# A change to a kernel

A Trainium2 kernel in raw Bass. Each change is traced through the code before it is run; then its result is given, and at the end why.

## The inputs

From the reference program:

~~~python
kernel_name = 'mk_xattn_ffn_d1_seqx_r2_2a6144'
~~~

The reference program's inputs, by name, type and shape:

~~~text
x: float32 [1, 4096, 512]
ctx_1024: float32 [1, 3202, 512]
L0_xattn_Wk: float32 [512, 512]
L0_xattn_Wv: float32 [512, 512]
L0_xattn_bv: float32 [512]
L0_xattn_Wq: float32 [512, 512]
L0_xattn_bq: float32 [512]
L0_xattn_Wo: float32 [512, 512]
L0_xattn_bo: float32 [512]
L0_ffn_w_router: float32 [512, 16]
L0_ffn_w_fc: float32 [16, 512, 256]
L0_ffn_w_gate: float32 [16, 512, 256]
L0_ffn_w_proj: float32 [16, 256, 512]
~~~

## The kernel

This version passes the check below. Parts that the changes do not touch are left out, as marked.

~~~python
from contextlib import ExitStack
import concourse.bass as bass
from concourse import mybir
ALU = mybir.AluOpType
ACT = mybir.ActivationFunctionType
AX_X = mybir.AxisListType.X
F32, F16, BF16, I32 = mybir.dt.float32, mybir.dt.float16, mybir.dt.bfloat16, mybir.dt.int32
P = 128
EPS = 1e-5
XN_S = 2.0 ** 10
W_S = 2.0 ** 10
CTX_S = 2.0 ** 7
Q_S = 2.0 ** 7
# ... lines 14 to 16 left out
def three_passes(pe, out, stationary, moving, first, last):
    s_hi, s_lo = stationary
    m_hi, m_lo = moving
    pe.matmul(out, s_hi, m_hi, start=first, stop=False)
    pe.matmul(out, s_hi, m_lo, start=False, stop=False)
    return pe.matmul(out, s_lo, m_hi, start=False, stop=last)
def build(nc, x, ctx_in, Wk, Wv, bv, Wq, bq, Wo, bo, w_router, w_fc, w_gate, w_proj, out):
    _, T, D = x.shape
    S = ctx_in.shape[1]
    E, _, H = w_fc.shape
    KT = D // P
    NT = T // P
    G4 = 4
    NG = NT // G4
    NK = S // P
    TAIL = S - NK * P
    CAP = 2 * T // E
# ... lines 34 to 36 left out
    ctx2 = ctx_in.rearrange("a s d -> (a s) d")
    out_t = out.rearrange("a (n p) d -> (a n) p d", p=P)
    q_dram = nc.dram_tensor("q_dram", [NT, KT, P, 2 * P], F16, kind="Internal").ap()
    x1_dram = nc.dram_tensor("x1_dram", [NT, P, D], F32, kind="Internal").ap()
    rows_dram = nc.dram_tensor("rows_dram", [T, 2 * D], F16, kind="Internal").ap()
    TW = 16
    tbl_dram = nc.dram_tensor("tbl_dram", [2 * E * CAP, TW], F32, kind="Internal").ap()
    eo_dram = nc.dram_tensor("eo_dram", [E * CAP, D], F32, kind="Internal").ap()
    with ExitStack() as whole:
        def sem(name):
            return whole.enter_context(nc.semaphore(name))
        def sb(name, shape, dt, ctx=whole):
            return ctx.enter_context(nc.sbuf_tensor(name, shape, dt))
        ident = sb("ident", [P, P], F32)
# ... lines 51 to 53 left out
        bo_row = sb("bo_row", [P, D], F32)
# ... lines 55 to 60 left out
        s_const = sem("s_const")
        with ExitStack() as attn:
# ... lines 63 to 69 stand in the diff
    return nc
def setup(nc, v):
    sb, sem = v["sb"], v["sem"]
    x_t, ctx2, q_dram, tbl_dram, TW = (v[n] for n in ("x_t", "ctx2", "q_dram", "tbl_dram", "TW"))
# ... lines 74 to 80 stand in the diff
        c_raw = sb("c_raw", [P, 3, D], F32, c)
        xnT = sb("xnT", [P, 2, KT, 2, G4 * P], F16, c)
# ... lines 83 to 105 stand in the diff
        s_x = [sem(f"s_x{i}") for i in range(G4)]
        s_c = [sem(f"s_c{i}") for i in range(3)]
        s_tail = sem("s_tail")
        s_zero = sem("s_zero")
# ... lines 110 to 116 left out
        xT_lo = sem("xT_lo")
# ... lines 118 to 123 stand in the diff
        qb_pe = sem("qb_pe")
        qb_ready = sem("qb_ready")
        q_f_ready = sem("q_f_ready")
# ... lines 127 to 129 left out
        wo_pe = sem("wo_pe")
        wo_sb = sem("wo_sb")
        bvb = sem("bvb")
        bo_pe = sem("bo_pe")
# ... lines 134 to 140 stand in the diff
            @block.sync
            def _(sp):
                def load_x(n, k):
# ... lines 144 to 153 stand in the diff
                    sp.wait_ge(q_hi, G4 * g + k + 1)
                    sp.wait_ge(q_lo, G4 * g + k + 1)
                    sp.dma_start(q_dram[bass.ds(g * G4, G4), k].rearrange("j p c -> p j c"),
# ... lines 157 to 159 left out
                    load_x(n, n % G4)
# ... lines 161 to 180 stand in the diff
                    sp.wait_ge(q_out[i], 16 * NG * 2)
            @block.gpsimd
            def _(pool):
                pool.memset(ident[:], 0.0).then_inc(s_const, 1)
                pool.memset(nhalf[:], -0.5).then_inc(s_const, 1)
                pool.memset(eps_c[:], EPS).then_inc(s_const, 1)
                pool.memset(ones[:], 1.0).then_inc(s_const, 1)
                pool.memset(zrow[:], 0.0).then_inc(s_zr, 1)
# ... lines 189 to 192 left out
                pool.tensor_copy(ident16[:], ident[:]).then_inc(s_const, 1)
# ... lines 194 to 198 left out
                def q_low(g, k):
                    pool.wait_ge(q_hi, G4 * g + k + 1)
                    pool.tensor_tensor(q_st[:, k % 2, :, 1, :], q_f[:, k % 2].rearrange("p (j c) -> p j c", c=P),
                                       q_st[:, k % 2, :, 0, :], ALU.subtract).then_inc(q_lo, 1)
                for n in range(2 * G4):
                    deviation(n)
                def step(g, more_x):
                    for k in range(G4):
                        if more_x:
                            deviation(G4 * (g + 2) + k)
                        q_low(g, k)
# ... lines 210 to 212 left out
                step(NG - 1, False)
            @block.scalar
            def _(act):
# ... lines 216 to 226 stand in the diff
                    act.activation(out, bank[4 + u % 2][:], ACT.Copy, scale=W_S).then_inc(mm_hi, 1)
                def xT_high(g, k, b):
                    act.wait_ge(xT_pe, G4 * g + k + 1)
# ... lines 230 to 283 stand in the diff
                def stats(n, k, s_load):
# ... lines 285 to 288 left out
                def normed(n, k):
                    dve.wait_ge(rstd_ready, n + 1)
                    dve.tensor_scalar(xs[:, k, :], x_raw[:, k, :], mv[:, 0:1], rstd[:],
                                      ALU.subtract, ALU.mult).then_inc(xs_ready, 1)
                def xT_low(g, k, b):
                    dve.wait_ge(xT_hi, G4 * g + k + 1)
                    dve.scalar_tensor_tensor(out=xnT[:, b, :, 1, k * P:(k + 1) * P],
# ... lines 296 to 307 stand in the diff
                                             op0=ALU.mult, op1=ALU.subtract).then_inc(c_lo, 1)
                def q_high(g, k):
                    wait_for(dve, q_out[k % 2], 16 * (2 * g + k // 2))
                    dve.wait_ge(q_f_ready, G4 * g + k + 1)
                    dve.tensor_copy(q_st[:, k % 2, :, 0, :],
                                    q_f[:, k % 2].rearrange("p (j c) -> p j c", c=P)).then_inc(q_hi, 1)
                def product_low(u, out, hi, n_hi):
                    dve.wait_ge(mm_hi, n_hi)
                    dve.scalar_tensor_tensor(out=out, in0=bank[4 + u % 2][:], scalar=W_S, in1=hi,
                                             op0=ALU.mult, op1=ALU.subtract).then_inc(mm_free, 1)
# ... lines 318 to 331 stand in the diff
                            stats(G4 * (g + 2) + k, k, 16 * (g + 3))
                        if more:
# ... lines 334 to 339 stand in the diff
                step(0, 0, True, True)
                with dve.Fori(1, NG - 3, 2) as g:
                    step(g, 1, True, True)
                    step(g + 1, 0, True, True)
                step(NG - 3, 1, True, True)
                step(NG - 2, 0, True, False)
                step(NG - 1, 1, False, False)
# ... lines 347 to 362 stand in the diff
                def xT(g, k):
                    pe.wait_ge(xs_ready, G4 * g + k + 1)
                    if not isinstance(g, int) or G4 * g + k >= 2:
                        pe.wait_ge(xT_lo, G4 * g + k - 1)
                    for t in range(KT):
                        last = pe.transpose(bank[k % 2][:, t * P:(t + 1) * P], xs[:, k, t * P:(t + 1) * P], ident[:])
# ... lines 369 to 375 stand in the diff
                def q_mm(g, k, b):
                    if k == 0:
                        pe.wait_ge(xT_lo, G4 * (g + 1))
                    if k >= 2 or not isinstance(g, int) or g > 0:
                        pe.wait_ge(q_f_ready, G4 * g + k - 1)
                    for t in range(KT):
                        last = three_passes(pe, bank[4 + k % 2][:],
# ... lines 383 to 459 stand in the diff
def attend(nc, v):
    sb, sem = v["sb"], v["sem"]
    x_t, q_dram, x1_dram, rows_dram, w_router = (v[n] for n in ("x_t", "q_dram", "x1_dram", "rows_dram", "w_router"))
# ... lines 463 to 469 stand in the diff
    width = [min(512, S - 512 * c) for c in range(NCH)]
    tiles = [min(4, NK - 4 * b) for b in range(NB)]
    SKIP = float(1 << 20)
    with ExitStack() as c_:
        def buf(name, shape, dt):
            return sb(name, shape, dt, c_)
        qt = buf("qt", [P, KT, 2 * P], F16)
        s_sb = buf("s_sb", [P, S], F32)
        p_sb = buf("p_sb", [P, S], F32)
        pT = buf("pT", [P, NK, 2, P], F16)
        mxc = buf("mxc", [P, NCH], F32)
# ... lines 481 to 492 stand in the diff
        xs2 = buf("xs2", [P, D], F32)
        row16 = buf("row16", [P, 2 * D], F16)
# ... lines 495 to 510 left out
        before = buf("before", [P, P], BF16)
# ... lines 512 to 524 left out
        acc = c_.enter_context(nc.psum_tensor("acc", [P, 512], F32))
        ps_t = c_.enter_context(nc.psum_tensor("ps_t", [P, 512], F32))
        ps_m = c_.enter_context(nc.psum_tensor("ps_m", [P, 512], F32))
# ... lines 528 to 535 left out
        t_pe = sem("t_pe")
# ... lines 537 to 547 stand in the diff
        x1_out = sem("x1_out")
# ... lines 549 to 555 left out
        xT_ev = sem("xT_ev")
# ... lines 557 to 560 left out
        idx_rdy = sem("idx_rdy")
# ... lines 562 to 565 left out
        with nc.Block() as block:
# ... lines 567 to 583 left out
                def step(t, post, more):
                    if more:
                        sp.wait_ge(sc_pe, NCH * (t + 2))
                        load_q(t + 2)
                    if post:
                        store_x1(t - 1)
                        store_rows(t - 1)
                    sp.wait_ge(xb_rdy, t + 1)
                    if more or post:
                        load_x(t + 1)
# ... lines 594 to 640 left out
                def step(t):
                    deviation(t - 1)
                    add_bias(t)
                    scatter(t - 1)
# ... lines 645 to 652 left out
            def _(act):
                def high(t, b):
                    n = tiles[b]
                    act.wait_ge(t_pe, NB * t + b + 1)
                    act.activation(pT[:, 4 * b:4 * b + n, 0, :], pt[b % 2][:, 0:n * P].rearrange("p (j c) -> p j c", c=P),
                                   ACT.Copy).then_inc(pt_hi, 1)
                def exponentials(t):
                    act.wait_ge(bias_rdy, t + 1)
                    if not isinstance(t, int) or t > 0:
                        act.wait_ge(t_pe, NB * t)
# ... lines 663 to 671 stand in the diff
                    act.activation(row16[:, 0:D], xs2[:], ACT.Copy, scale=XN_S).then_inc(xs_hi, 1)
                def xT_copy(t):
                    act.wait_ge(xT_pe2, t + 1)
                    act.activation(xT2[:], ps_t[:].rearrange("p (j c) -> p j c", c=P), ACT.Copy).then_inc(xT_ev, 1)
                def router_sum(t):
                    act.wait_ge(oh_rdy, t + 1)
                    act.activation(rex[:], lg[:], ACT.Exp, bias=negm[:],
# ... lines 679 to 696 stand in the diff
                step(0, False, True)
                step(1, True, True)
# ... lines 699 to 705 stand in the diff
                act.wait_ge(rx_done, NT)
            @block.vector
            def _(dve):
                def evacuate(t, c):
# ... lines 710 to 712 left out
                    dve.tensor_scalar(s_sb[:, 512 * c:512 * c + width[c]], sc[c % 3][:, 0:width[c]], 1.0, None,
                                      ALU.mult, ALU.max, accum_out=mxc[:, c:c + 1]).then_inc(sc_ev, 1)
                def bias(t):
# ... lines 716 to 718 left out
                    dve.tensor_scalar(negb[:], mx[:], -SM / (CTX_S * Q_S), PR_LN * LN2,
# ... lines 720 to 728 stand in the diff
                def low(t, b):
                    n = tiles[b]
                    dve.wait_ge(pt_hi, NB * t + b + 1)
                    if b == NB - 1:
# ... lines 733 to 751 stand in the diff
                    dve.drain()
                    dve.bn_aggr(mv[:], st6[:]).then_inc(mv_rdy, 1)
                def normed(t):
                    dve.wait_ge(rs_rdy, t + 1)
                    dve.tensor_scalar(xs2[:], x1[:], mv[:, 0:1], rstd[:], ALU.subtract, ALU.mult).then_inc(xs_rdy, 1)
                def rows_low(t):
                    dve.wait_ge(xs_hi, t + 1)
                    dve.scalar_tensor_tensor(out=row16[:, D:2 * D], in0=xs2[:], scalar=XN_S, in1=row16[:, 0:D],
                                             op0=ALU.mult, op1=ALU.subtract).then_inc(xs_lo, 1)
# ... lines 761 to 769 left out
                def route(t):
# ... lines 771 to 783 left out
                def place(t):
# ... lines 785 to 795 left out
                    dve.tensor_scalar(ic[:], ib[:], float(CAP), SKIP, ALU.is_ge, ALU.mult)
                    dve.tensor_tensor(ib[:], ib[:], sg[:], ALU.mult)
                    dve.drain()
# ... lines 799 to 830 stand in the diff
                bias(0)
                step(0, False, True)
                step(1, True, True)
# ... lines 834 to 841 stand in the diff
                route(NT - 1)
                place(NT - 1)
                dve.wait_ge(tot_pe, 1)
                dve.tensor_copy(tot1[:], ps_t[:, 0:E]).then_inc(tot_rdy, 1)
            @block.tensor
            def _(pe):
# ... lines 848 to 857 left out
                def transposed(t, b):
                    wait_for(pe, pt_lo, NB * t if b < 2 else NB * t + b - 1)
# ... lines 860 to 864 left out
                    if b == NB - 1:
                        pe.wait_ge(tail_rdy, t + 1)
                        last = pe.transpose(pt[b % 2][0:3 * TAIL, P:2 * P], tail3[:].rearrange("p a k -> p (a k)"), ident[:])
# ... lines 868 to 874 stand in the diff
                        three_passes(pe, acc[:], (pT[:, k, 0, :], pT[:, k, 1, :]), (vv[:, k, 0, :], vv[:, k, 1, :]),
# ... lines 876 to 894 stand in the diff
                        last = pe.transpose(ps_t[:, k * P:(k + 1) * P], xs2[:, k * P:(k + 1) * P], ident[:])
# ... lines 896 to 901 stand in the diff
                def places(t):
                    pe.wait_ge(oh_rdy, t + 1)
                    pe.matmul(ps_m[:, 0:2 * E], before[:], oh[:].rearrange("p k e -> p (k e)"), start=True, stop=False)
                    pe.matmul(ps_m[:, 0:2 * E], ones_b[:], acc_oh[:].rearrange("p k e -> p (k e)"),
                              start=False, stop=True).then_inc(pos_pe, 1)
# ... lines 907 to 929 stand in the diff
                for c in range(NCH):
                    scores(0, c)
                step(0, False, True)
                step(1, True, True)
# ... lines 934 to 941 stand in the diff
                pe.wait_ge(idx_rdy, NT)
                pe.matmul(ps_t[:, 0:E], ones_b[:], acc_oh[:, 0, :], start=True, stop=True).then_inc(tot_pe, 1)
def experts(nc, v):
    sb, sem = v["sb"], v["sem"]
    w_fc, w_gate, w_proj, out_t = (v[n] for n in ("w_fc", "w_gate", "w_proj", "out_t"))
    x1_dram, rows_dram, eo_dram = (v[n] for n in ("x1_dram", "rows_dram", "eo_dram"))
    tbl_dram, TW, T, ident = v["tbl_dram"], v["TW"], v["T"], v["ident"]
    D, KT, NT, E, CAP, H = (v[n] for n in ("D", "KT", "NT", "E", "CAP", "H"))
# ... lines 950 to 954 left out
    with ExitStack() as c_:
        def buf(name, shape, dt):
            return sb(name, shape, dt, c_)
# ... lines 958 to 972 left out
        xT = buf("xTe", [P, KT, 2, CAP], F16)
# ... lines 974 to 1013 left out
        with nc.Block() as block:
# ... lines 1015 to 1032 left out
                def step(e, before, more_gf, more_p):
                    if more_gf:
                        sp.wait_ge(wgl, 2 * (e + 2))
                        load_gf(e + 2)
                    if before:
                        for j in range(J):
                            store(e - 1, j)
                    if more_p:
                        sp.wait_ge(wpl, e + 1)
                        load_p(e + 1)
# ... lines 1043 to 1133 left out
            def _(dve):
# ... lines 1135 to 1211 left out
                with dve.Fori(0, NT // (PER * SETS)) as m:
                    for i in range(SETS):
# ... lines 1214 to 1217 left out
                        for q in range(2):
                            for j in range(PER):
                                y = x1s[:, bass.ds(PER * n + j, 1), :].rearrange("p a d -> p (a d)")
                                last = dve.scalar_tensor_tensor(out=y, in0=got[:, i, 2 * j + q, :],
# ... lines 1222 to 1262 left out
                def step(e, b, before, more):
                    for u in range(4):
                        up(e, u, b)
                    if more:
                        for j in range(J):
                            rows_T(e + 1, j)
                    if before:
                        for j in range(J):
                            down(e - 1, j, 1 - b)
# ... lines 1272 to 1305 left out
~~~

## The check

Each version is built for the chip and then run in the instruction-level simulator with its race detector on. The run must end, and the outputs must be finite and agree with the reference within bounds. A version can fail by a data race, a semaphore race, a deadlock, NaN or inf, wrong values, a read of memory that it has not written, or a refusal by the build. The simulator fills memory that was never written with NaN and refuses most reads of bytes that still belong to an earlier tile. The race detector takes semaphore waits and drains, with what follows from them, as order. Queue order serves between TensorE's matmuls and transposes, except in the row-tile case below; on another engine it does not order a compute instruction's write after an earlier compute instruction's read, whatever the distance. It also counts as data races, when nothing orders them, two engines on one PSUM bank and 32-partition quadrant, reads included; two matmuls from different row tiles of one tiling mode into one bank and quadrant; and two Pool instructions in which different Q7 cores both read or both write the same 16 partitions, the cores being counted from each operand's start partition. A wait on an engine's compute instruction covers its earlier compute instructions. Most reads of SBUF or PSUM bytes last written under another tensor's name are refused, padding included.

## Change 1, to the kernel above

~~~diff
--- before.py
+++ after.py
@@ -63,7 +63,6 @@
             kT = sb("kT", [P, KT, 2, S], F16, attn)
             vv = sb("vv", [P, NK, 2, D], F16, attn)
             v_tail = sb("v_tail", [3 * TAIL, D], F16, attn)
-            g_w = sb("g_w", [P, KT, 2, D], F16, attn)
             setup(nc, locals())
             attend(nc, locals())
         experts(nc, locals())
@@ -74,7 +73,7 @@
     Wk, Wv, bv, Wq, bq, Wo, bo = (v[n] for n in ("Wk", "Wv", "bv", "Wq", "bq", "Wo", "bo"))
     D, S, KT, NT, G4, NG, NK, TAIL, E, CAP = (v[n] for n in ("D", "S", "KT", "NT", "G4", "NG", "NK", "TAIL", "E", "CAP"))
     ident, ident16, nhalf, eps_c, bo_row, s_const = (v[n] for n in ("ident", "ident16", "nhalf", "eps_c", "bo_row", "s_const"))
-    kT, vv, v_tail, g_w = v["kT"], v["vv"], v["v_tail"], v["g_w"]
+    kT, vv, v_tail = v["kT"], v["vv"], v["v_tail"]
     with ExitStack() as c:
         x_raw = sb("x_raw", [P, G4, D], F32, c)
         xs = sb("xs", [P, G4, D], F32, c)
@@ -83,23 +82,26 @@
         q_f = sb("q_f", [P, 2, G4 * P], F32, c)
         q_st = sb("q_st", [P, 2, G4, 2, P], F16, c)
         m_w = sb("m_w", [P, KT, 2, D], F16, c)
+        g_w = sb("g_w", [P, KT, 2, D], F16, c)
         w_a = sb("w_a", [P, KT, D], F32, c)
         w_b = sb("w_b", [P, KT, D], F32, c)
+        w_c = sb("w_c", [P, KT, D], F32, c)
         woT = sb("woT", [P, KT, D], F32, c)
         bq_c = sb("bq_c", [P, KT], F32, c)
         bv_c = sb("bv_c", [P, KT], F32, c)
         bo_1 = sb("bo_1", [1, D], F32, c)
         ones = sb("ones", [P, P], F32, c)
-        bv_b = sb("bv_b", [P, KT, P], F32, c)
+        bv_b = q_f[:, 0, :].rearrange("p (k c) -> p k c", c=P)
         qb = sb("qb", [P, KT], F32, c)
         st6 = sb("st6", [P, 6], F32, c)
         mv = sb("mv", [P, 2], F32, c)
         var_e = sb("var_e", [P, 1], F32, c)
         rstd = sb("rstd", [P, 1], F32, c)
-        zrow = sb("zrow", [P, E * CAP * TW // P], F32, c)
-        tail_f = sb("tail_f", [3 * TAIL, D], F32, c)
-        tail_hi = sb("tail_hi", [3 * TAIL, D], F16, c)
-        tail_lo = sb("tail_lo", [3 * TAIL, D], F16, c)
+        ZW = E * CAP * TW // P // 4
+        zrow = sb("zrow", [P, ZW], F32, c)
+        tail_f = sb("tail_f", [TAIL, D], F32, c)
+        tail_hi = sb("tail_hi", [TAIL, D], F16, c)
+        tail_lo = sb("tail_lo", [TAIL, D], F16, c)
         bank = [c.enter_context(nc.psum_tensor(f"bank{i}", [P, 512], F32)) for i in range(8)]
         s_w = [sem(f"s_w{i}") for i in range(4)]
         s_b = sem("s_b")
@@ -118,6 +120,9 @@
         c_pe = sem("c_pe")
         c_hi = sem("c_hi")
         c_lo = sem("c_lo")
+        v_pe = sem("v_pe")
+        v_hi = sem("v_hi")
+        v_lo = sem("v_lo")
         mm_pe = sem("mm_pe")
         mm_hi = sem("mm_hi")
         mm_free = sem("mm_free")
@@ -134,7 +139,7 @@
         bo_done = sem("bo_done")
         tail_step = sem("tail_step")
         kt_pe = sem("kt_pe")
-        kt_hi = sem("kt_hi")
+        kt_hi, kt_lo = sem("kt_hi"), sem("kt_lo")
         s_vt = sem("s_vt")
         w_free = sem("w_free")
         with nc.Block() as block:
@@ -144,10 +149,13 @@
                     sp.dma_start(x_raw[:, k, :], x_t[n, :, :]).then_inc(s_x[k], 16)
                 def load_c(n, j):
                     sp.dma_start(c_raw[:, j, :], ctx2[bass.ds(n * P, P), :]).then_inc(s_c[j], 16)
-                sp.dma_start(w_a[:], Wq.rearrange("(k p) d -> p k d", p=P)).then_inc(s_w[0], 16)
-                sp.dma_start(w_b[:], Wk.rearrange("(k p) d -> p k d", p=P)).then_inc(s_w[1], 16)
+                sp.dma_start(w_b[:], Wo.rearrange("(k p) d -> p k d", p=P)).then_inc(s_w[0], 16)
+                sp.dma_start(w_a[:], Wv.rearrange("(k p) d -> p k d", p=P)).then_inc(s_w[1], 16)
                 for k in range(G4):
                     load_x(k, k)
+                sp.dma_start(w_c[:], Wk.rearrange("(k p) d -> p k d", p=P)).then_inc(s_w[2], 16)
+                sp.wait_ge(wo_pe, KT)
+                sp.dma_start(w_b[:], Wq.rearrange("(k p) d -> p k d", p=P)).then_inc(s_w[3], 16)
                 for j in range(3):
                     load_c(j, j)
                 def store_q(g, k):
@@ -161,20 +169,17 @@
                 def step(g, more_x, more_c):
                     for k in range(G4):
                         if more_c and k < 3:
-                            sp.wait_ge(c_lo, 3 * g + k + 1)
+                            sp.wait_ge(c_pe, 3 * g + k + 1)
                             load_c(3 * (g + 1) + k, k)
                         store_q(g, k)
                         if more_x:
                             sp.wait_ge(xs_ready, G4 * (g + 2) + k + 1)
                             load_x(G4 * (g + 3) + k, k)
-                sp.wait_ge(qb_pe, 1)
-                sp.dma_start(w_a[:], Wv.rearrange("(k p) d -> p k d", p=P)).then_inc(s_w[2], 16)
-                sp.dma_start(w_b[:], Wo.rearrange("(k p) d -> p k d", p=P)).then_inc(s_w[3], 16)
                 with sp.Fori(0, NG - 3) as g:
                     step(g, True, True)
                 step(NG - 3, False, True)
                 step(NG - 2, False, True)
-                sp.wait_ge(c_lo, 3 * (NG - 1) + 1)
+                sp.wait_ge(c_pe, 3 * (NG - 1) + 1)
                 load_c(NK - 1, 0)
                 step(NG - 1, False, False)
                 for i in range(2):
@@ -216,11 +221,11 @@
                 act.dma_start(bq_c[:], bq.rearrange("(k p) -> p k", p=P), allow_slow_non_contiguous=True).then_inc(s_b, 16)
                 act.dma_start(bv_c[:], bv.rearrange("(k p) -> p k", p=P), allow_slow_non_contiguous=True).then_inc(s_b, 16)
                 act.dma_start(bo_1[:], bo.rearrange("(a d) -> a d", a=1)).then_inc(s_b, 16)
-                for i in range(3):
-                    act.dma_start(tail_f[TAIL * i:TAIL * (i + 1), :], ctx2[NK * P:S, :]).then_inc(s_tail, 16)
+                act.dma_start(tail_f[:], ctx2[NK * P:S, :]).then_inc(s_tail, 16)
                 act.wait_ge(s_zr, 1)
-                for h in range(2):
-                    act.dma_start(tbl_dram[h * E * CAP:(h + 1) * E * CAP].rearrange("(p r) c -> p (r c)", p=P),
+                n_zero = P * ZW // TW
+                for h in range(8):
+                    act.dma_start(tbl_dram[h * n_zero:(h + 1) * n_zero].rearrange("(p r) c -> p (r c)", p=P),
                                   zrow[:]).then_inc(s_zero, 16)
                 def product_high(u, out):
                     act.wait_ge(mm_pe, u + 1)
@@ -230,54 +235,61 @@
                     act.activation(xnT[:, b, :, 0, k * P:(k + 1) * P],
                                    bank[k % 2][:].rearrange("p (t c) -> p t c", c=P), ACT.Copy,
                                    scale=XN_S).then_inc(xT_hi, 1)
-                def ctx_high(n, j, g1):
-                    act.wait_ge(s_c[j], 16 * g1)
-                    act.activation(vv[:, bass.ds(n, 1), 0, :].rearrange("p a d -> p (a d)"), c_raw[:, j, :],
-                                   ACT.Copy, scale=CTX_S).then_inc(c_hi, 1)
+                def values_high(n, j):
+                    act.wait_ge(v_pe, n + 1)
+                    act.activation(vv[:, bass.ds(n, 1), 0, :].rearrange("p a d -> p (a d)"), bank[6 + j % 2][:],
+                                   ACT.Copy, scale=1.0 / W_S).then_inc(v_hi, 1)
+                def ctx_high(n, j):
                     act.wait_ge(c_pe, n + 1)
                     act.activation(kT[:, :, 0, bass.ds(n * P, P)],
                                    bank[2 + j % 2][:].rearrange("p (t c) -> p t c", c=P),
                                    ACT.Copy, scale=CTX_S).then_inc(c_hi, 1)
                 def q_float(g, k):
-                    act.wait_ge(mm_pe, KT + G4 * g + k + 1)
+                    act.wait_ge(mm_pe, 2 * KT + G4 * g + k + 1)
                     if k >= 2 or not isinstance(g, int) or g > 0:
                         act.wait_ge(q_lo, G4 * g + k - 1)
                     act.activation(q_f[:, k % 2], bank[4 + k % 2][:], ACT.Identity, bias=qb[:, k:k + 1],
                                    scale=Q_S / (XN_S * W_S)).then_inc(q_f_ready, 1)
-                for k in range(G4):
+                for u in range(KT):
+                    act.wait_ge(wo_pe, u + 1)
+                    act.activation(woT[:, u, :], bank[2 + u % 2][:], ACT.Copy).then_inc(wo_sb, 1)
+                for k in range(2):
                     xT_high(0, k, 0)
                 for u in range(KT):
-                    product_high(u, m_w[:, u, 0, :])
+                    product_high(u, g_w[:, u, 0, :])
+                for k in range(2, G4):
+                    xT_high(0, k, 0)
+                act.wait_ge(bo_pe, 1)
+                act.activation(bo_row[:], bank[6][:], ACT.Copy).then_inc(bo_done, 1)
+                for u in range(KT):
+                    product_high(KT + u, m_w[:, u, 0, :])
                 act.wait_ge(qb_ready, 1)
                 def step(g, b, more):
                     for k in range(G4):
                         if more:
                             xT_high(g + 1, k, 1 - b)
                         if k < 3:
-                            ctx_high(3 * g + k, k, g + 1)
+                            ctx_high(3 * g + k, k)
+                        if k > 0:
+                            values_high(3 * g + k - 1, k - 1)
                         q_float(g, k)
                 step(0, 0, True)
                 with act.Fori(1, NG - 1, 2) as g:
                     step(g, 1, True)
                     step(g + 1, 0, True)
                 step(NG - 1, 1, False)
-                ctx_high(NK - 1, 0, NG + 1)
+                ctx_high(NK - 1, 0)
                 act.wait_ge(kt_pe, 1)
-                act.activation(kT[:, :, 0, NK * P:S], bank[7][:, 0:KT * TAIL].rearrange("p (t c) -> p t c", c=TAIL),
+                act.activation(kT[:, :, 0, NK * P:S], bank[3][:, 0:KT * TAIL].rearrange("p (t c) -> p t c", c=TAIL),
                                ACT.Copy, scale=CTX_S).then_inc(kt_hi, 1)
-                for u in range(KT):
-                    act.wait_ge(wo_pe, u + 1)
-                    act.activation(woT[:, u, :], bank[u % 2][:], ACT.Copy).then_inc(wo_sb, 1)
-                for u in range(KT):
-                    act.wait_ge(mm_pe, KT + NT + u + 1)
-                    act.activation(g_w[:, u, 0, :], bank[4 + u % 2][:], ACT.Copy, scale=W_S).then_inc(mm_hi, 1)
-                act.wait_ge(bo_pe, 1)
-                act.activation(bo_row[:], bank[6][:], ACT.Copy).then_inc(bo_done, 1)
+                values_high(NK - 1, 0)
+                act.wait_ge(v_pe, NK + 1)
+                act.activation(tail_hi[:], bank[7][0:TAIL, :], ACT.Copy, scale=1.0 / W_S).then_inc(tail_step, 1)
                 act.wait_ge(tail_step, 2)
-                act.dma_start(v_tail[0:2 * TAIL, :], tail_hi[0:2 * TAIL, :]).then_inc(s_vt, 16)
-                act.dma_start(v_tail[2 * TAIL:3 * TAIL, :], tail_lo[2 * TAIL:3 * TAIL, :]).then_inc(s_vt, 16)
-                act.wait_ge(s_vt, 32)
-                act.wait_ge(s_zero, 32)
+                for i, part in enumerate((tail_hi, tail_hi, tail_lo)):
+                    act.dma_start(v_tail[TAIL * i:TAIL * (i + 1), :], part[:]).then_inc(s_vt, 16)
+                act.wait_ge(s_vt, 48)
+                act.wait_ge(s_zero, 16 * 8)
                 act.wait_ge(bo_done, 1)
             @block.vector
             def _(dve):
@@ -296,12 +308,14 @@
                                              in0=bank[k % 2][:].rearrange("p (t c) -> p t c", c=P), scalar=XN_S,
                                              in1=xnT[:, b, :, 0, k * P:(k + 1) * P],
                                              op0=ALU.mult, op1=ALU.subtract).then_inc(xT_lo, 1)
+                def values_low(n, j):
+                    dve.wait_ge(v_hi, n + 1)
+                    dve.scalar_tensor_tensor(out=vv[:, bass.ds(n, 1), 1, :].rearrange("p a d -> p (a d)"),
+                                             in0=bank[6 + j % 2][:], scalar=1.0 / W_S,
+                                             in1=vv[:, bass.ds(n, 1), 0, :].rearrange("p a d -> p (a d)"),
+                                             op0=ALU.mult, op1=ALU.subtract).then_inc(v_lo, 1)
                 def ctx_low(n, j):
-                    dve.wait_ge(c_hi, 2 * n + 2)
-                    dve.scalar_tensor_tensor(out=vv[:, bass.ds(n, 1), 1, :].rearrange("p a d -> p (a d)"),
-                                             in0=c_raw[:, j, :], scalar=CTX_S,
-                                             in1=vv[:, bass.ds(n, 1), 0, :].rearrange("p a d -> p (a d)"),
-                                             op0=ALU.mult, op1=ALU.subtract)
+                    dve.wait_ge(c_hi, n + 1)
                     dve.scalar_tensor_tensor(out=kT[:, :, 1, bass.ds(n * P, P)],
                                              in0=bank[2 + j % 2][:].rearrange("p (t c) -> p t c", c=P), scalar=CTX_S,
                                              in1=kT[:, :, 0, bass.ds(n * P, P)],
@@ -318,14 +332,21 @@
                 for k in range(G4):
                     stats(k, k, 16)
                     normed(k, k)
+                for k in range(KT):
+                    dve.tensor_scalar(bv_b[:, k, :], ones[:], bv_c[:, k:k + 1], None, ALU.mult).then_inc(bvb, 1)
+                for k in range(2):
+                    xT_low(0, k, 0)
+                for u in range(KT):
+                    product_low(u, g_w[:, u, 1, :], g_w[:, u, 0, :], u + 1)
+                for k in range(2, G4):
+                    xT_low(0, k, 0)
                 for k in range(G4):
-                    xT_low(0, k, 0)
                     stats(G4 + k, k, 32)
                     normed(G4 + k, k)
                 for u in range(KT):
-                    product_low(u, m_w[:, u, 1, :], m_w[:, u, 0, :], u + 1)
+                    product_low(u, m_w[:, u, 1, :], m_w[:, u, 0, :], KT + u + 1)
                 dve.wait_ge(qb_pe, 1)
-                dve.tensor_scalar(qb[:], bank[6][:, 0:KT], Q_S, None, ALU.mult).then_inc(qb_ready, 1)
+                dve.tensor_scalar(qb[:], bank[7][:, 0:KT], Q_S, None, ALU.mult).then_inc(qb_ready, 1)
                 def step(g, b, more, more_x):
                     for k in range(G4):
                         if more_x:
@@ -334,6 +355,8 @@
                             xT_low(g + 1, k, 1 - b)
                         if k < 3:
                             ctx_low(3 * g + k, k)
+                        if k > 0:
+                            values_low(3 * g + k - 1, k - 1)
                         if more_x:
                             normed(G4 * (g + 2) + k, k)
                         q_high(g, k)
@@ -347,16 +370,12 @@
                 ctx_low(NK - 1, 0)
                 dve.wait_ge(kt_hi, 1)
                 dve.scalar_tensor_tensor(out=kT[:, :, 1, NK * P:S],
-                                         in0=bank[7][:, 0:KT * TAIL].rearrange("p (t c) -> p t c", c=TAIL),
-                                         scalar=CTX_S, in1=kT[:, :, 0, NK * P:S], op0=ALU.mult, op1=ALU.subtract)
-                for k in range(KT):
-                    dve.tensor_scalar(bv_b[:, k, :], ones[:], bv_c[:, k:k + 1], None, ALU.mult).then_inc(bvb, 1)
-                for u in range(KT):
-                    product_low(u, g_w[:, u, 1, :], g_w[:, u, 0, :], KT + u + 1)
-                dve.wait_ge(s_tail, 48)
-                dve.tensor_scalar(tail_hi[:], tail_f[:], CTX_S, None, ALU.mult).then_inc(tail_step, 1)
+                                         in0=bank[3][:, 0:KT * TAIL].rearrange("p (t c) -> p t c", c=TAIL),
+                                         scalar=CTX_S, in1=kT[:, :, 0, NK * P:S],
+                                         op0=ALU.mult, op1=ALU.subtract).then_inc(kt_lo, 1)
+                values_low(NK - 1, 0)
                 dve.wait_ge(tail_step, 1)
-                dve.scalar_tensor_tensor(out=tail_lo[:], in0=tail_f[:], scalar=CTX_S, in1=tail_hi[:],
+                dve.scalar_tensor_tensor(out=tail_lo[:], in0=bank[7][0:TAIL, :], scalar=1.0 / W_S, in1=tail_hi[:],
                                          op0=ALU.mult, op1=ALU.subtract).then_inc(tail_step, 1)
             @block.tensor
             def _(pe):
@@ -369,7 +388,7 @@
                     last.then_inc(xT_pe, 1)
                 def cT(n, j, g1):
                     pe.wait_ge(s_c[j], 16 * g1)
-                    pe.wait_ge(c_lo, n if j == 0 else n - 1)
+                    wait_for(pe, c_lo, n if j == 0 else n - 1)
                     for t in range(KT):
                         last = pe.transpose(bank[2 + j % 2][:, t * P:(t + 1) * P], c_raw[:, j, t * P:(t + 1) * P], ident[:])
                     last.then_inc(c_pe, 1)
@@ -383,77 +402,77 @@
                                             (m_w[:, t, 0, k * P:(k + 1) * P], m_w[:, t, 1, k * P:(k + 1) * P]),
                                             (xnT[:, b, t, 0, :], xnT[:, b, t, 1, :]), t == 0, t == KT - 1)
                     last.then_inc(mm_pe, 1)
+                def times_g(out, n_rows, col):
+                    for t in range(KT):
+                        last = three_passes(pe, out, (kT[:, t, 0, bass.ds(col, n_rows)], kT[:, t, 1, bass.ds(col, n_rows)]),
+                                            (g_w[:, t, 0, :], g_w[:, t, 1, :]), t == 0, t == KT - 1)
+                    last.then_inc(v_pe, 1)
+                def values(n, j):
+                    pe.wait_ge(c_lo, n + 1)
+                    wait_for(pe, v_lo, n if j == 0 else n - 1)
+                    times_g(bank[6 + j % 2][:], P, n * P)
+                def weight_product(u, a, b, first):
+                    wait_for(pe, mm_free, first + u - 1)
+                    for t in range(KT):
+                        last = pe.matmul(bank[4 + u % 2][:], a[:, t, u * P:(u + 1) * P], b[:, t, :],
+                                         start=(t == 0), stop=(t == KT - 1))
+                    last.then_inc(mm_pe, 1)
                 pe.wait_ge(s_const, 5)
-                for k in range(G4):
-                    xT(0, k)
                 pe.wait_ge(s_w[0], 16)
-                pe.wait_ge(s_w[1], 16)
                 for u in range(KT):
                     if u >= 2:
-                        pe.wait_ge(mm_free, u - 1)
+                        pe.wait_ge(wo_sb, u - 1)
                     for t in range(KT):
-                        last = pe.matmul(bank[4 + u % 2][:], w_a[:, t, u * P:(u + 1) * P], w_b[:, t, :],
-                                         start=(t == 0), stop=(t == KT - 1))
-                    last.then_inc(mm_pe, 1)
+                        last = pe.transpose(bank[2 + u % 2][:, t * P:(t + 1) * P], w_b[:, t, u * P:(u + 1) * P], ident[:])
+                    last.then_inc(wo_pe, 1)
+                for k in range(2):
+                    xT(0, k)
+                pe.wait_ge(s_w[1], 16)
+                pe.wait_ge(wo_sb, KT)
+                for u in range(KT):
+                    weight_product(u, w_a, woT, 0)
+                for k in range(2, G4):
+                    xT(0, k)
                 pe.wait_ge(s_b, 48)
+                pe.wait_ge(bvb, KT)
+                for t in range(KT):
+                    pe.matmul(bank[6][:], bv_b[:, t, :], woT[:, t, :], start=(t == 0), stop=False)
+                pe.matmul(bank[6][:], ones[0:1, :], bo_1[:], start=False, stop=True).then_inc(bo_pe, 1)
+                pe.wait_ge(s_w[2], 16)
+                pe.wait_ge(s_w[3], 16)
+                for u in range(KT):
+                    weight_product(u, w_b, w_c, KT)
                 for u in range(KT):
                     for t in range(KT):
-                        last = pe.matmul(bank[6][:, u:u + 1], w_b[:, t, u * P:(u + 1) * P], bq_c[:, t:t + 1],
+                        last = pe.matmul(bank[7][:, u:u + 1], w_c[:, t, u * P:(u + 1) * P], bq_c[:, t:t + 1],
                                          start=(t == 0), stop=(t == KT - 1))
                 last.then_inc(qb_pe, 1)
-                pe.wait_ge(mm_free, KT)
+                pe.wait_ge(mm_free, 2 * KT)
+                pe.wait_ge(bo_done, 1)
+                pe.wait_ge(qb_ready, 1)
                 def step(g, b, more):
                     for k in range(G4):
                         if more:
                             xT(g + 1, k)
                         if k < 3:
                             cT(3 * g + k, k, g + 1)
+                        if k > 0:
+                            values(3 * g + k - 1, k - 1)
                         q_mm(g, k, b)
-                def first_step():
-                    for k in range(G4):
-                        xT(1, k)
-                        if k < 3:
-                            pe.wait_ge(s_c[k], 16)
-                            if k == 2:
-                                pe.wait_ge(c_lo, 1)
-                            for t in range(KT):
-                                last = pe.transpose(bank[2 + k % 2][:, t * P:(t + 1) * P],
-                                                    c_raw[:, k, t * P:(t + 1) * P], ident[:])
-                            last.then_inc(c_pe, 1)
-                        q_mm(0, k, 0)
-                first_step()
+                step(0, 0, True)
                 with pe.Fori(1, NG - 1, 2) as g:
                     step(g, 1, True)
                     step(g + 1, 0, True)
                 step(NG - 1, 1, False)
                 cT(NK - 1, 0, NG + 1)
-                pe.wait_ge(s_tail, 48)
+                pe.wait_ge(s_tail, 16)
                 for t in range(KT):
-                    last = pe.transpose(bank[7][:, t * TAIL:(t + 1) * TAIL], tail_f[0:TAIL, t * P:(t + 1) * P],
+                    last = pe.transpose(bank[3][:, t * TAIL:(t + 1) * TAIL], tail_f[:, t * P:(t + 1) * P],
                                         ident[0:TAIL, 0:TAIL])
                 last.then_inc(kt_pe, 1)
-                pe.wait_ge(s_w[2], 16)
-                pe.wait_ge(s_w[3], 16)
-                for u in range(KT):
-                    if u >= 2:
-                        pe.wait_ge(wo_sb, u - 1)
-                    for t in range(KT):
-                        last = pe.transpose(bank[u % 2][:, t * P:(t + 1) * P], w_b[:, t, u * P:(u + 1) * P], ident[:])
-                    last.then_inc(wo_pe, 1)
-                pe.wait_ge(wo_sb, KT)
-                for u in range(KT):
-                    if u >= 2:
-                        pe.wait_ge(mm_free, KT + u - 1)
-                    else:
-                        pe.wait_ge(q_f_ready, NT - 1 + u)
-                    for t in range(KT):
-                        last = pe.matmul(bank[4 + u % 2][:], w_a[:, t, u * P:(u + 1) * P], woT[:, t, :],
-                                         start=(t == 0), stop=(t == KT - 1))
-                    last.then_inc(mm_pe, 1)
-                pe.wait_ge(bvb, KT)
-                for t in range(KT):
-                    pe.matmul(bank[6][:], bv_b[:, t, :], woT[:, t, :], start=(t == 0), stop=False)
-                pe.matmul(bank[6][:], ones[0:1, :], bo_1[:], start=False, stop=True).then_inc(bo_pe, 1)
+                values(NK - 1, 0)
+                pe.wait_ge(kt_lo, 1)
+                times_g(bank[7][0:TAIL, :], TAIL, NK * P)
 def wait_for(engine, semaphore, n):
     if not isinstance(n, int) or n > 0:
         engine.wait_ge(semaphore, n)
@@ -463,7 +482,7 @@
     tbl_dram, TW = v["tbl_dram"], v["TW"]
     D, S, KT, NT, NK, TAIL, E, CAP, SM = (v[n] for n in ("D", "S", "KT", "NT", "NK", "TAIL", "E", "CAP", "SM"))
     ident, nhalf, eps_c, bo_row = (v[n] for n in ("ident", "nhalf", "eps_c", "bo_row"))
-    kT, vv, v_tail, g_w = v["kT"], v["vv"], v["v_tail"], v["g_w"]
+    kT, vv, v_tail = v["kT"], v["vv"], v["v_tail"]
     R12, PP, M12, SE, OH2, tot1 = (v[n] for n in ("R12", "PP", "M12", "SE", "OH2", "tot1"))
     NCH = -(-S // 512)
     NB = -(-NK // 4)
@@ -481,12 +500,11 @@
         mx = buf("mx", [P, 1], F32)
         negb = buf("negb", [P, 1], F32)
         rsum = buf("rsum", [P, 1], F32)
+        rs_v = buf("rs_v", [P, 1], F32)
         rinv = buf("rinv", [P, 1], F32)
         th16 = buf("th16", [P, TAIL], F16)
         tail3 = buf("tail3", [P, 3, TAIL], F32)
         tailT = buf("tailT", [3 * TAIL, P], F16)
-        o_n = buf("o_n", [P, D], F32)
-        oT = buf("oT", [P, KT, 2, P], F16)
         x_in = buf("x_in", [P, D], F32)
         xb = buf("xb", [P, D], F32)
         x1 = buf("x1", [P, D], F32)
@@ -537,11 +555,6 @@
         pt_hi = sem("pt_hi")
         pt_lo = sem("pt_lo")
         pv_pe = sem("pv_pe")
-        on_rdy = sem("on_rdy")
-        oT_pe = sem("oT_pe")
-        oT_hi = sem("oT_hi")
-        oT_lo = sem("oT_lo")
-        pj_pe = sem("pj_pe")
         x_ld = sem("x_ld")
         xb_rdy = sem("xb_rdy")
         x1_rdy = sem("x1_rdy")
@@ -663,9 +676,6 @@
                         act.wait_ge(tail_rdy, t)
                     act.activation(p_sb[:], s_sb[:], ACT.Exp, bias=negb[:], scale=SM / (CTX_S * Q_S),
                                    accum_out=rsum[:]).then_inc(exp_done, 1)
-                def oT_high(t):
-                    act.wait_ge(oT_pe, t + 1)
-                    act.activation(oT[:, :, 0, :], ps_t[:].rearrange("p (j c) -> p j c", c=P), ACT.Copy).then_inc(oT_hi, 1)
                 def rows_high(t):
                     act.wait_ge(xs_rdy, t + 1)
                     wait_for(act, r_out, 16 * t)
@@ -679,18 +689,14 @@
                                    accum_out=SE[:, bass.ds(t, 1)]).then_inc(rx_done, 1)
                 def step(t, post, more):
                     if post:
-                        oT_high(t - 1)
+                        rows_high(t - 1)
+                        xT_copy(t - 1)
                     for b in range(3):
                         high(t, b)
                     if post:
-                        rows_high(t - 1)
-                    high(t, 3)
-                    if post:
-                        xT_copy(t - 1)
-                    for b in range(4, NB):
+                        router_sum(t - 1)
+                    for b in range(3, NB):
                         high(t, b)
-                    if post:
-                        router_sum(t - 1)
                     if more:
                         exponentials(t + 1)
                 exponentials(0)
@@ -699,7 +705,6 @@
                 with act.Fori(2, NT - 1) as t:
                     step(t, True, True)
                 step(NT - 1, True, False)
-                oT_high(NT - 1)
                 rows_high(NT - 1)
                 xT_copy(NT - 1)
                 router_sum(NT - 1)
@@ -720,9 +725,10 @@
                                       ALU.mult, ALU.add).then_inc(bias_rdy, 1)
                 def tail(t):
                     dve.wait_ge(exp_done, t + 1)
-                    dve.reciprocal(rinv[:], rsum[:])
+                    dve.tensor_scalar(rs_v[:], rsum[:], CTX_S, None, ALU.mult)
                     dve.tensor_copy(th16[:], p_sb[:, NK * P:S])
                     dve.drain()
+                    dve.reciprocal(rinv[:], rs_v[:])
                     dve.tensor_copy(tail3[:, 0, :], th16[:])
                     dve.tensor_copy(tail3[:, 2, :], th16[:])
                     dve.tensor_tensor(tail3[:, 1, :], p_sb[:, NK * P:S], th16[:], ALU.subtract).then_inc(tail_rdy, 1)
@@ -733,19 +739,11 @@
                         dve.tensor_copy(tailT[:], pt[b % 2][0:3 * TAIL, P:2 * P])
                     dve.tensor_tensor(pT[:, 4 * b:4 * b + n, 1, :], pt[b % 2][:, 0:n * P].rearrange("p (j c) -> p j c", c=P),
                                       pT[:, 4 * b:4 * b + n, 0, :], ALU.subtract).then_inc(pt_lo, 1)
-                def divide(t):
+                def residual(t):
                     dve.wait_ge(pv_pe, t + 1)
-                    wait_for(dve, oT_pe, t)
-                    dve.tensor_scalar(o_n[:], acc[:], rinv[:], None, ALU.mult).then_inc(on_rdy, 1)
-                def oT_low(t):
-                    dve.wait_ge(oT_hi, t + 1)
-                    dve.tensor_tensor(oT[:, :, 1, :], ps_t[:].rearrange("p (j c) -> p j c", c=P), oT[:, :, 0, :],
-                                      ALU.subtract).then_inc(oT_lo, 1)
-                def residual(t):
-                    dve.wait_ge(pj_pe, t + 1)
                     dve.wait_ge(xb_rdy, t + 1)
                     wait_for(dve, x1_out, 16 * t)
-                    dve.scalar_tensor_tensor(out=x1[:], in0=ps_m[:], scalar=1.0 / (CTX_S * W_S), in1=xb[:],
+                    dve.scalar_tensor_tensor(out=x1[:], in0=acc[:], scalar=rinv[:], in1=xb[:],
                                              op0=ALU.mult, op1=ALU.add).then_inc(x1_rdy, 1)
                     dve.drain()
                     dve.bn_stats(st6[:], x1[:])
@@ -799,32 +797,29 @@
                     dve.tensor_tensor(ia[:], ia[:], ib[:], ALU.add).then_inc(idx_rdy, 1)
                 def step(t, post, more):
                     if post:
-                        divide(t - 1)
+                        residual(t - 1)
                     for c in range(NCH if more else 0):
                         evacuate(t + 1, c)
                         if c == 2 and post:
-                            oT_low(t - 1)
+                            normed(t - 1)
+                            rows_low(t - 1)
                     if more:
                         bias(t + 1)
                     elif post:
-                        oT_low(t - 1)
+                        normed(t - 1)
+                        rows_low(t - 1)
                     tail(t)
                     low(t, 0)
                     low(t, 1)
                     if post:
-                        residual(t - 1)
+                        route(t - 1)
                     low(t, 2)
-                    if post:
-                        normed(t - 1)
-                        rows_low(t - 1)
                     low(t, 3)
                     low(t, 4)
                     if post:
-                        route(t - 1)
+                        place(t - 1)
                     low(t, 5)
                     low(t, 6)
-                    if post:
-                        place(t - 1)
                 dve.wait_ge(a_const, 10)
                 for c in range(NCH):
                     evacuate(0, c)
@@ -834,8 +829,6 @@
                 with dve.Fori(2, NT - 1) as t:
                     step(t, True, True)
                 step(NT - 1, True, False)
-                divide(NT - 1)
-                oT_low(NT - 1)
                 residual(NT - 1)
                 normed(NT - 1)
                 rows_low(NT - 1)
@@ -868,7 +861,7 @@
                     last.then_inc(t_pe, 1)
                 def times_context(t, b):
                     if b == 0:
-                        wait_for(pe, on_rdy, t)
+                        wait_for(pe, x1_rdy, t)
                     pe.wait_ge(pt_lo, NB * t + b + 1)
                     for j in range(tiles[b]):
                         k = 4 * b + j
@@ -876,19 +869,6 @@
                                      k == 0, False)
                     if b == NB - 1:
                         pe.matmul(acc[:], tailT[:], v_tail[:], start=False, stop=True).then_inc(pv_pe, 1)
-                def oT_pe_(t):
-                    pe.wait_ge(on_rdy, t + 1)
-                    wait_for(pe, xT_ev, t)
-                    for k in range(KT):
-                        last = pe.transpose(ps_t[:, k * P:(k + 1) * P], o_n[:, k * P:(k + 1) * P], ident[:])
-                    last.then_inc(oT_pe, 1)
-                def project(t):
-                    pe.wait_ge(oT_lo, t + 1)
-                    wait_for(pe, idx_rdy, t)
-                    for k in range(KT):
-                        last = three_passes(pe, ps_m[:], (oT[:, k, 0, :], oT[:, k, 1, :]), (g_w[:, k, 0, :], g_w[:, k, 1, :]),
-                                            k == 0, k == KT - 1)
-                    last.then_inc(pj_pe, 1)
                 def xT_pe_(t):
                     pe.wait_ge(xs_rdy, t + 1)
                     for k in range(KT):
@@ -896,6 +876,7 @@
                     last.then_inc(xT_pe2, 1)
                 def logits(t):
                     pe.wait_ge(xT_ev, t + 1)
+                    wait_for(pe, idx_rdy, t)
                     for k in range(KT):
                         last = pe.matmul(ps_m[:, 0:E], xT2[:, k, :], w_r[:, k, :], start=(k == 0), stop=(k == KT - 1))
                     last.then_inc(lg_pe, 1)
@@ -907,23 +888,19 @@
                 def step(t, post, more):
                     for c in range(NCH if more else 0):
                         scores(t + 1, c)
-                        if c == 1 and post:
-                            oT_pe_(t - 1)
+                        if c == 4 and post:
+                            xT_pe_(t - 1)
                     if post and not more:
-                        oT_pe_(t - 1)
+                        xT_pe_(t - 1)
                     transposed(t, 0)
                     transposed(t, 1)
                     if post:
-                        project(t - 1)
+                        logits(t - 1)
                     for b in range(NB):
                         times_context(t, b)
                         if b + 2 < NB:
                             transposed(t, b + 2)
-                        if post and b == 2:
-                            xT_pe_(t - 1)
                         if post and b == 3:
-                            logits(t - 1)
-                        if post and b == 5:
                             places(t - 1)
                 pe.wait_ge(a_const, 10)
                 pe.wait_ge(a_wr, 16)
@@ -934,8 +911,6 @@
                 with pe.Fori(2, NT - 1) as t:
                     step(t, True, True)
                 step(NT - 1, True, False)
-                oT_pe_(NT - 1)
-                project(NT - 1)
                 xT_pe_(NT - 1)
                 logits(NT - 1)
                 places(NT - 1)
~~~

### Trace

1. Inventory in diff order.
 - `g_w` leaves the attention scope and becomes a setup buffer.
 - Setup gains `w_c`. `bv_b` becomes a view of `q_f[:, 0, :]`. `zrow` and the tail buffers shrink.
 - Semaphores `v_pe`, `v_hi`, `v_lo` and `kt_lo` are added.
 - SP loads Wo to `w_b`, Wv to `w_a` and Wk to `w_c`, then Wq to `w_b` after `wo_pe`. Context reloads wait on `c_pe`.
 - ACT does one tail load, eight zero stores, `values_high`, an early `woT`, `g_w`, `bo_row` and `m_w`, and three `v_tail` copies.
 - DVE gets `values_low`, a shorter `ctx_low`, and an early `bv_b`, `g_w` and `m_w`.
 - PE gets `times_g`, `values`, `weight_product` and a new prologue, with banks 2 to 7 reassigned.
 - Attention loses `o_n`, `oT` and the projection. `residual` reads `acc` with `rinv`, and the steps are reordered.

2. Space. NB is 7 from the steps `low(t, 0)` to `low(t, 6)`, NK = 3·NG + 1, and NG is even by the two-step loops, so NG = 8, NK = 25, NT = 32 and T = 4096. With D = 512, `w_c` adds 8192 bytes, `bv_b` returns 2048 and `zrow` goes from 4096 to 1024. The setup peak grows by 3072 bytes. The unprinted persistent tables stop an exact total. With TAIL at most 42, the known tensors come to about 203 KiB plus about 3 KiB of persistent ones, against about 208 KiB usable by the Trainium skill's SBUF page. No refusal is shown.

3. Weight buffer reuse. `w_b` holds Wo until four groups of transposes raise `wo_pe` to 4. SP runs `sp.wait_ge(wo_pe, KT)` before loading Wq, so the reload is ordered. The product `weight_product(u, w_b, w_c, KT)` waits on `s_w[2]` and `s_w[3]`, one DMA each.

4. Banks in the prologue. Banks 2 and 3 serve Wo, and u = 2 waits `wo_sb` 1. `pe.wait_ge(wo_sb, KT)` precedes the later use. Banks 4 and 5: u = 2 waits `mm_free` 1. For the second product, first = 4, so u = 0 waits 3 (bank 4's last reader was product 2) and u = 1 waits 4. Bank 6 is guarded by `bo_done`, and bank 7 by `qb_ready`. These close.

5. Is the alias `bv_b` safe against `q_f`? ACT first writes `q_f[:, 0]` in `q_float(0, 0)`, after `mm_pe` reaches 9. PE issues that group after the `bo_pe` matmuls, and the wait covers earlier PE instructions. The view is written under the name of `q_f` and has 4 × 128 = 512 elements. The overwrite side closes.

6. Is the input side of `bv_b` ordered? The moved DVE line is `dve.tensor_scalar(bv_b[:, k, :], ones[:], bv_c[:, k:k + 1], None, ALU.mult).then_inc(bvb, 1)`. It reads two tensors, `ones` and `bv_c`. `ones` is written by Pool before the deviations. `normed` waits `rstd_ready`, and if Pool's deviations raise that, the wait covers the memset. Their lines are left out.

7. `bv_c` is written by `act.dma_start(bv_c[:], bv.rearrange(...)).then_inc(s_b, 16)`. The three DMAs of `s_b` total 48. The printed waiter is `pe.wait_ge(s_b, 48)`. Formerly DVE reached `bv_b` only after `qb_pe`, `c_hi` and `kt_hi`, all of which follow PE's `s_b` wait, so the load was ordered through them.

8. What precedes the read now? DVE runs `stats(k, k, 16)` and `normed(k, k)` for k = 0 to 3, then `bv_b`. The `s_load` argument in `stats` is the x-load count, and `normed` waits `rstd_ready`. Those follow the x loads from SP and the deviation on Pool. No PE signal has been consumed: the first ones on DVE, through `xT_hi` in `xT_low(0, 0, 0)`, come after `bv_b`. PE's own `s_b` wait comes later still, after both halves of the xT work and the first weight product.

9. Could the x load's semaphore imply the bias load? The x DMA is issued from SP on `s_x[k]` and the bias DMA from ACT on `s_b`. The Trainium skill's DMA page says that the order available is the DMA's own completion semaphore. Four lines of `stats`, and the Pool lines that define the deviation, are left out. They serve x statistics, and nothing printed suggests an `s_b` wait there. So the DMA write of `bv_c` and the DVE read are unordered. If the load happens to land first the values are right, but the detector goes by waits.

10. Main loop. `cT` for j = 0 waits `c_lo` n, because bank 2 was used by n−1. For j = 2 it waits n−1, because bank 2 was used by n−2. `values` uses banks 6 and 7 by the same rule on `v_lo`, with `c_lo` n+1 covering both halves of `kT`. At n = 24 it waits `v_lo` 24, which frees bank 7 for the tail. `wait_for` drops the zero waits of the first trip. In step order, PE issues `values(3g+k-1)` after `cT(3g+k)`, and ACT and DVE follow the same order, so no cycle appears.

11. Tail. `times_g(bank[7][0:TAIL, :], ...)` waits `kt_lo` 1. ACT waits `v_pe` 26 and DVE waits `tail_step` 1. Both read bank 7 in turn. `s_vt` reaches 48 and `s_zero` reaches 128, matching their waits. Eight stores of 1024 rows cover 8192 × 2 rows only if n_zero is 2048: P·ZW/TW = 128·256/16 = 2048, so all 16384 rows are cleared.

12. Attention. `residual(t-1)` reads `rinv` before `tail(t)` rewrites it, with a drain between. PE's `times_context(t, 0)` waits `x1_rdy` t, so `acc` is read first. `logits` waits `xT_ev` t+1 and `idx_rdy` t, which guard `ps_t` and `ps_m`. The factor CTX_S in `rs_v` divides the value scale out: XN_S is not involved, and `g_w` carries W_S, removed by `1.0 / W_S`.

13. Weighing. The moved `bv_b` block lost the transitive wait that ordered the `bv_c` load, and this holds on every schedule because no printed chain carries `s_b` to DVE by then. The space margin is a smaller doubt. The forecast is a data race on `bv_c` between ACT's DMA and the Vector read.

Verdict before the run: it fails with a data race (chance of passing: 8 in 100).

### Result

The version failed with a data race.

~~~text
RaceCondition: Single-core race (core 0)
READ(bv_c) without proper synchronization with prior op WRITE(bv_c) that updates s_b to 32, but this READ only waited on s_b >= 0. The prior op is SDMA packets on HWDGE queue of Activation (qActDynamicHW) engines 0,1,2,3,4,5,6,7,8,9,10,11,12,13,14,15 (#1 on engine 0).
Prior Instruction I-380 : ACT DMACopy out=[dt.float32@bv_c_set:[[4, 128], [1, 4], [1, 1]]] in=[dt.float32@in_L0_xattn_bv_dram_set:[[1, 128], [128, 4], [1, 1]]] queue=qActDynamicHW mode=Copy oob_is_err=True cce_op=AluOpType.bypass single_packet=False ant_dge_precooked=True  update:S[s_b]+=16
Current Instruction I-731 : DVE TensorScalarPtr out=[dt.float32@q_f_set:[[1024, 128], [1, 128]]] in=[dt.float32@ones_set:[[128, 128], [1, 128]], dt.float32@bv_c_set:[[4, 128], [1, 1]]] op0=AluOpType.mult reverse0=False op1=AluOpType.bypass reverse1=False apply_transpose=False is_tensor_scalar_addr=False is_scalar_tensor_tensor=False is_tensor_tensor_scan=False negate_second_output=False  update:S[bvb]++1
~~~

## Trying a fix

Steps 6 to 9 found this fault. I-380 is ACT's `bv_c` load, whose completion brings `s_b` to 32; I-731 is the moved Vector `tensor_scalar`, which has waited on `s_b` only for 0. A repair must make Vector wait for 48, since the three loads share the semaphore.

~~~diff
--- before.py
+++ after.py
@@ -333,4 +333,5 @@
                     stats(k, k, 16)
                     normed(k, k)
+                dve.wait_ge(s_b, 48)
                 for k in range(KT):
                     dve.tensor_scalar(bv_b[:, k, :], ones[:], bv_c[:, k:k + 1], None, ALU.mult).then_inc(bvb, 1)
~~~

The full count of 48 shows that all three `s_b` loads have landed, so `bv_c` is ordered before all four Vector reads. ACT issues those loads before its waits on compute, so no cycle arises, and no buffer grows. PE's later `s_b` wait already orders `bq_c` and `bo_1`. The remaining risk is a later fault that this race hid, above all in the reordered attention steps, whose left-out waits cannot be read; their printed counts close. Chance of passing: 87 in 100.

The patched version passed the check.

The run confirms that `dve.wait_ge(s_b, 48)` clears the race and that no later fault stood behind it; the patched version was not run on a chip. The patch cures the fault, gives up only Vector's freedom to start before the three loads land, and keeps all of the change. "A repair must make Vector wait for 48" is too strict: a semaphore of its own for the `bv_c` load, with a Vector wait for 16 and PE's `s_b` wait lowered to 32, would order the read too.

## Why change 1 failed

The Trainium skill's DMA page gives the rule: a reader must be ordered behind the DMA's full completion count. Before the change, `dve.wait_ge(qb_pe, 1)` carried PE's `s_b` wait to Vector.

A chip has the same hazard, since finished x loads say nothing about `bv_c`. A late load would put stale bytes into `bv_b` and then into `bo_row`. How often that would happen was not measured.

The trace in hindsight. The forecast was right. Steps 7 to 9 decided it and hold: the old transitive order through `qb_pe`, no PE signal consumed on Vector before the moved loop, and `s_x` unable to stand in for `s_b`.

Step 11 has a false figure: "Eight stores of 1024 rows". Each store covers n_zero = 128·256/16 = 2048 rows, and eight cover 16384, as the same step then computes.

Steps 6, 8 and 9 leaned on left-out lines of Pool and `stats`. The message confirms step 9's reading of `s_b`. The build went through, which settles step 2's space doubt. The patched version passes, which settles for this check the bank, tail and attention orders of steps 4 and 10 to 12, and the order of `ones` in step 6.

To carry over. When a block moves earlier on its engine, list each DMA-loaded operand it reads and find the wait on that load's own semaphore that still precedes it. Include waits formerly inherited through another engine's signals.
